# Conditioned sequence mixing, mixture-of-experts FFN layers and a quantised tail

A Trainium2 kernel in raw Bass, and a series of changes to it. Each change is traced through the code, then its result is given.

Each engine runs its own instruction stream, and hand-counted semaphores order every hand-over between them. Setup takes four batches of four channel tiles: ScalarE and VectorE form gated activations in `sg`, and ScalarE and GpSimd split them into high and low halves `Z[0]` and `Z[1]`. FFN units then stream weights through two `raw` slots, split them the same way into `W`, and TensorE multiplies three high/low products per tile, into the `hbk` banks for hidden values and the `obk` banks for outputs. Routed experts run as eight pairs in `expert_pair`, with weight quantisation and the three later layers' ratios interleaved. A pipelined tail handles the last FFN layers, keeping five tiles at stages A to E in one pass.

## The inputs

The reference program's inputs, by name, type and shape:

~~~text
x: float32 [4, 512, 512]
fside_BxSxS_0: float32 [4, 512, 512]
cond_512: float32 [4, 128]
L0_cond_w: float32 [512]
L0_cond_u: float32 [512]
L0_ffn_w_router: float32 [512, 16]
L0_ffn_we1: float32 [16, 512, 256]
L0_ffn_we3: float32 [16, 512, 256]
L0_ffn_we2: float32 [16, 256, 512]
L0_ffn_ws1: float32 [512, 1024]
L0_ffn_ws3: float32 [512, 1024]
L0_ffn_ws2: float32 [1024, 512]
L1_cond_w: float32 [512]
L1_cond_u: float32 [512]
L1_ffn_w_router: float32 [512, 128]
L1_ffn_w_gate: float32 [512, 2048]
L1_ffn_w_up: float32 [512, 2048]
L1_ffn_w_down: float32 [256, 512]
L1_ffn_amplitudes: float32 [128, 8, 2]
L1_ffn_expert_scale: float32 [128]
L1_ffn_shared_w_gate: float32 [512, 512]
L1_ffn_shared_w_up: float32 [512, 512]
L1_ffn_shared_w_down: float32 [512, 512]
L2_cond_w: float32 [512]
L2_cond_u: float32 [512]
L2_ffn_w1: float32 [2048, 512]
L2_ffn_b1: float32 [2048]
L2_ffn_w2: float32 [512, 2048]
L2_ffn_b2: float32 [512]
L3_cond_w: float32 [512]
L3_cond_u: float32 [512]
L3_ffn_w_gate: float32 [2048, 512]
L3_ffn_w_up: float32 [2048, 512]
L3_ffn_w_down: float32 [512, 2048]
~~~

## The kernel

This version passes the check below. Parts that the changes do not touch are left out, as marked.

~~~python
import concourse.bass as bass
from concourse import mybir
F32 = mybir.dt.float32
F32R = mybir.dt.float32r
BF16 = mybir.dt.bfloat16
FP8 = mybir.dt.float8e4
U32 = mybir.dt.uint32
ALU = mybir.AluOpType
ACT = mybir.ActivationFunctionType
AX = mybir.AxisListType
RADD = bass.bass_isa.ReduceOp.add
P = 128
D = 512
C = D // P
NB = 4
S = 512
T = NB * S
Q = S // P
E0, K0 = 16, 4
E1, KB, K1 = 128, 8, 4
HU = 256
F = 2048
SHARED0 = 1024 // HU
SHARED1 = 512 // HU
BLOCK = 32
MAGIC = 12582912.0
EXPONENT = 0x7F800000
TINY = 2.0 ** -120
CW_SLOTS = 2
def at_least(engine, sem, value):
    if not (isinstance(value, int) and value <= 0):
        engine.wait_ge(sem, value)
def alone(engine, passed):
    engine.nop().then_inc(passed, 1)
def adaln_ffn_kernel(nc, A, out):
# ... lines 36 to 46 left out
    def sem(name):
        return nc.alloc_semaphore(name)
    def dram(name, shape, dt):
        return nc.dram_tensor(name, shape, dt).ap()
# ... lines 51 to 59 left out
    XT = sb("XT", [P, C, T], F32)
# ... lines 61 to 70 left out
    Z = [sb("Zh", [P, C, T], F32R), sb("Zl", [P, C, T], F32R)]
    w1_at = place[0] + 2 * 6 * 2 * HU * 4
    W = [[sb(f"W{u}{p}", [P, 6, 2 * HU], F32R) for p in "hl"] for u in range(2)]
    raw = [sb(f"raw{u}", [P, 2, 2 * HU], F32) for u in range(2)]
    g_at = place[0]
    G = [[sb(f"G{u}{p}", [P, 2, S], F32R) for p in "hl"] for u in range(2)]
# ... lines 77 to 119 left out
    RW = [ax("RWh", [P, C, P], F32R), ax("RWl", [P, C, P], F32R)]
# ... lines 121 to 177 left out
    bank = [nc.alloc_psum_tensor(f"bank{i}", [P, 512], F32) for i in range(8)]
# ... lines 179 to 297 left out
    s_xc = sem("s_xc")
    N0 = 4 * (SHARED0 + E0)
    U1 = SHARED0 + E0
    UK = U1 + SHARED1
    NK = 4 * UK
    NOUT = NK
    UD = UK + KB
    PQK = 3 * UK
    PQD = PQK + 2 * KB
    def w_parts(pool):
        w1, w3, w2 = pool
        a = w1.rearrange("(c p) h -> p c h", p=P)
        b = w3.rearrange("(c p) h -> p c h", p=P)
        parts = [[(slice(0, HU), a[:, 2 * r:2 * r + 2, :]), (slice(HU, 2 * HU), b[:, 2 * r:2 * r + 2, :])]
                 for r in range(2)]
        if w2 is not None:
            w = w2.rearrange("(m p) d -> p m d", p=P)
            parts.append([(0, w[:, 0:1, :]), (1, w[:, 1:2, :])])
        return parts
    def shared0_pool(u):
        return (A["L0_ffn_ws1"][:, u * HU:(u + 1) * HU], A["L0_ffn_ws3"][:, u * HU:(u + 1) * HU],
                A["L0_ffn_ws2"][u * HU:(u + 1) * HU, :])
# ... lines 320 to 328 left out
    ALONG = {0: [("mx", "gate", 0)], 1: [("mx", "gate", 1)], 2: [("abs", "w1", 0), ("abs", "w1", 1)],
             3: [("mx", "up", 0)], 4: [("mx", "up", 1)], 5: [("mx", "down", 0)],
             6: [("abs", "w2", 0), ("abs", "w2", 1)], 7: [("mx", "down", 1)]}
    ALONG_FLAT = [x for s in range(8) for x in ALONG[s]]
    N_MX = sum(x[0] == "mx" for x in ALONG_FLAT)
    N_AB = len(ALONG_FLAT) - N_MX
    LAYS = {0: 0, 1: 1, 2: 2, 4: 3, 5: 4, 6: 5}
    MXD = 10
    HALF_PAIRS = KB // 4
    bz_t, bx, bh, bg, bu, bo, bq = bank[0], bank[1], bank[2:4], bank[4], bank[5], bank[6], bank[7]
    NT = T // P
    HC = F // D
    HH = F // 2
    HT = HH // P
    ALLX = 4 * (NOUT + 4)
    CA, CB, CC = 4, 3, 3
    def passes(engine, body):
        def stages(t):
            return "".join(s for s, lag in zip("ABCDE", (-1, 0, 1, 2, 3)) if 0 <= t - lag < NT)
# ... lines 348 to 352 left out
        for t in range(NT - 3, NT + 3):
            body(t, t % 2, stages(t))
    def tile_x(i):
        return XT[:, :, bass.ds(i * P, P)]
    def chan(t):
        return t[:, :].rearrange("p (c k) -> p c k", k=P)
    blk = lambda t: t.rearrange("p (n k) -> p n k", k=BLOCK)
    wide_blk = lambda t, n: t.rearrange("p (n o) -> p n o", o=1).to_broadcast([P, n, BLOCK])
    NZ, NI = D // BLOCK, F // BLOCK
    def tail_sp(sp):
# ... lines 363 to 379 left out
        for t in range(-1, NT + 3):
# ... lines 381 to 386 left out
            if t >= 3:
                e = t - 3
                sp.wait_ge(s_yo, e + 1)
                sp.dma_start(out[e // Q, (e % Q) * P:(e % Q + 1) * P, :].rearrange("p (c k) -> p c k", k=P),
                             XT[:, :, e * P:(e + 1) * P]).then_inc(s_out, 16)
        sp.wait_ge(s_out, 16 * NT)
    def tail_dve(v):
        v.wait_ge(s_x, ALLX)
        v.memset(magic[:, :], MAGIC).then_inc(s_mg, 1)
        def body(t, slot, stages):
            a, i, c, d, e = t + 1, t, t - 1, t - 2, t - 3
# ... lines 398 to 406 left out
            def gelu_max(k):
                v.wait_ge(s_ge, HC * i + k + 1)
                v.tensor_reduce(stB[:, 8 + k:9 + k], hh[:, k * D:(k + 1) * D], AX.X, ALU.max, apply_absolute_value=True).then_inc(s_hm, 1)
            if "B" in stages:
                for k in range(HC):
                    v.wait_ge(s_hp, HC * i + k + 1)
                    hk = hh[:, k * D:(k + 1) * D]
                    v.scalar_tensor_tensor(hk, bh[k % 2][:, :], sb2[:, 4:5], b1b[:, k * D:(k + 1) * D], ALU.mult, ALU.add).then_inc(s_hv, 1)
                    if k:
                        gelu_max(k - 1)
                gelu_max(HC - 1)
                v.wait_ge(s_hm, HC * i + HC)
                own_b(v.tensor_reduce(stB[:, 5:6], stB[:, 8:8 + HC], AX.X, ALU.max))
                own_b(v.tensor_scalar(stB[:, 5:6], stB[:, 5:6], 1e-5, 1.0 / 127.0, ALU.max, ALU.mult))
                v.reciprocal(stB[:, 12:13], stB[:, 5:6]).then_inc(s_hs, 1)
                own_b(v.tensor_scalar(stB[:, 7:8], stB[:, 5:6], wmean[:, 1:2], None, ALU.mult))
            if "A" in stages:
                v.wait_ge(s_t1, a + 1)
                own_a(v.tensor_reduce(sa[:, 0:1], bz_t[:, :], AX.X, ALU.max, apply_absolute_value=True))
                own_a(v.tensor_scalar(sa[:, 1:2], sa[:, 0:1], 1e-5, 1.0 / 127.0, ALU.max, ALU.mult))
                v.tensor_scalar(sa[:, 4:5], sa[:, 1:2], wmean[:, 0:1], None, ALU.mult)
                own_a(v.reciprocal(sa[:, 2:3], sa[:, 1:2]))
                own_a(v.tensor_scalar(tq[:, :], bz_t[:, :], sa[:, 2:3], MAGIC, ALU.mult, ALU.add))
                at_least(v, s_t3, a)
                v.tensor_scalar(qz[:, :], tq[:, :], MAGIC, 127.0, ALU.subtract, ALU.min).then_inc(s_qz, 1)
            for k in range(HC):
                if "D" in stages:
                    if k == 0:
                        at_least(v, s_i8, 2 * d)
                    v.wait_ge(s_sl3, HC * d + k + 1)
                    v.wait_ge(s_up, HC * d + k + 1)
                    v.tensor_tensor(it[:, k * D:(k + 1) * D], sl[k % 2][:, :], bu[:, :], ALU.mult).then_inc(s_gv, 1)
                if "C" in stages and k == 0:
                    v.wait_ge(s_sg3, c + 1)
                    v.wait_ge(s_t5, c + 1)
                    at_least(v, s_mzi, c)
                    v.tensor_tensor(z3[:, :], sgk[:, :], bx[:, :], ALU.mult).then_inc(s_z3, 1)
                    v.wait_ge(s_z3, c + 1)
                    own_c(v.tensor_reduce(bz[0][:, :], blk(z3[:, :]), AX.X, ALU.max, apply_absolute_value=True))
                    own_c(v.tensor_scalar(bz[1][:, :].bitcast(U32), bz[0][:, :].bitcast(U32), EXPONENT, None, ALU.bitwise_and))
                    at_least(v, s_mz, c)
                    own_c(v.tensor_scalar(bz[2][:, :], bz[1][:, :], TINY, 16.0, ALU.max, ALU.mult))
                    v.reciprocal(bz[3][:, :], bz[2][:, :]).then_inc(s_bz, 1)
                if "E" in stages and k == 0:
                    v.wait_ge(s_op3, e + 1)
                    v.tensor_tensor(tile_x(e), chan(bo), tile_x(e), ALU.add).then_inc(s_yo, 1)
                if "C" in stages and k == 2:
                    v.wait_ge(s_mzi, c + 1)
                    alone(v, s_passed["dve"])
                    v.tensor_scalar(mz8[:, :], mzi[:, :], 7.5 / 64, -7.5 / 64, ALU.min, ALU.max, saturate=False).then_inc(s_mz8, 1)
                if "B" in stages and k < 2:
                    part = slice(k * HH, (k + 1) * HH)
                    v.wait_ge(s_ht, 2 * i + k + 1)
                    at_least(v, s_t4, 2 * i)
                    v.tensor_scalar(qh[:, part], hh[:, part], MAGIC, 127.0, ALU.subtract, ALU.min).then_inc(s_qh, 1)
                if "D" in stages and k % 2:
                    part, blocks = slice(k // 2 * HH, (k // 2 + 1) * HH), slice(k // 2 * NI // 2, (k // 2 + 1) * NI // 2)
                    v.wait_ge(s_gv, HC * d + k + 1)
                    v.tensor_reduce(bi[0][:, blocks], blk(it[:, part]), AX.X, ALU.max, apply_absolute_value=True).then_inc(s_m3, 1)
            if "D" in stages:
                v.wait_ge(s_m3, 5 * d + 2)
                at_least(v, s_ibg, d)
                v.tensor_scalar(bi[1][:, :].bitcast(U32), bi[0][:, :].bitcast(U32), EXPONENT, None, ALU.bitwise_and).then_inc(s_m3, 1)
                v.wait_ge(s_m3, 5 * d + 3)
                v.tensor_scalar(bi[2][:, :], bi[1][:, :], TINY, 16.0, ALU.max, ALU.mult).then_inc(s_m3, 1)
                v.wait_ge(s_m3, 5 * d + 4)
                v.reciprocal(bi[3][:, :], bi[2][:, :]).then_inc(s_m3, 1)
                v.wait_ge(s_m3, 5 * d + 5)
                v.tensor_tensor(blk(it[:, 0:HH]), blk(it[:, 0:HH]), wide_blk(bi[3][:, 0:NI // 2], NI // 2), ALU.mult).then_inc(s_iu, 1)
                v.wait_ge(s_iu, d + 1)
                for u in range(2):
# ... lines 478 to 481 left out
                    alone(v, s_passed["dve"])
                    v.tensor_scalar(i8[:, part], it[:, part], 7.5 / 64, -7.5 / 64, ALU.min, ALU.max, saturate=False).then_inc(s_i8, 1)
                    if u == 0:
                        v.wait_ge(s_i8, 2 * d + 1)
# ... lines 486 to 666 left out
    def _(sp):
        vec = lambda name: A[name].rearrange("(c p) -> p c", p=P)
        with nc.allow_non_contiguous_dma("channel tables, once"):
            sp.dma_start(condb[:, :], A["cond_512"].rearrange("(o b) k -> o (b k)", o=1).to_broadcast([P, NB * P])).then_inc(s_small, 16)
            for l in range(4):
                sp.dma_start(wv_in[:, l, :], vec(f"L{l}_cond_w")).then_inc(s_small, 16)
                sp.dma_start(uv_in[:, l, :], vec(f"L{l}_cond_u")).then_inc(s_small, 16)
        def portion(parts, r, q, slot):
            at_least(sp, s_wlo, q - 1)
            if not isinstance(q, int):
                alone(sp, s_passed["sp"])
            for where, src in parts[r]:
                dst = raw[slot][:, where:where + 1, :] if isinstance(where, int) else raw[slot][:, :, where]
                sp.dma_start(dst, src).then_inc(s_raw[slot], 16)
        def unit(pool, q0, slot0, n=3):
            parts = w_parts(pool)
            for r in range(n):
                portion(parts, r, q0 + r, (slot0 + r) % 2)
# ... lines 685 to 692 left out
        for b in range(NB):
            for i in range(C * b, C * (b + 1)):
                sp.wait_ge(s_fev, i + 1)
                sp.dma_start(ft[i], kt[i % 2][:, :]).then_inc(s_fst[i % 2], 16)
            if b + 2 < NB:
                load_batch(b + 2)
            if b == 1:
                portion(w_parts(shared0_pool(0)), 2, 2, 0)
        for u in range(1, 3):
            unit(shared0_pool(u), 3 * u, u % 2)
        sp.wait_ge(s_rat, NB * C)
        sp.wait_ge(s_z, NB * C)
        sp.wait_ge(s_fst[0], 16 * 8)
        sp.wait_ge(s_fst[1], 16 * 8)
        sp.dma_start(rw_raw[:, :, 0:E0], A["L0_ffn_w_router"].rearrange("(c p) e -> p c e", p=P)).then_inc(s_rwl, 16)
        unit(shared0_pool(3), 9, 1, 2)
        def expert_pool(e):
            pick = lambda w: w[bass.ds(e, 1)].rearrange("o d h -> (o d) h")
            return (pick(A["L0_ffn_we1"]), pick(A["L0_ffn_we3"]), pick(A["L0_ffn_we2"]))
        def store_cw(b):
            sp.wait_ge(s_rev[2], b + 1)
            for q in range(Q):
                sp.dma_start(cw_rows[:, b * S + q * P:b * S + (q + 1) * P], cwT[32 * q:32 * q + E0, 0:P]).then_inc(s_cst, 16)
        portion(w_parts(shared0_pool(3)), 2, 11, 1)
        store_cw(0)
# ... lines 718 to 724 left out
        def along(j, s8):
            first = sum(len(ALONG[s]) for s in range(s8))
            for k, (kind, name, a) in enumerate(ALONG[s8]):
                idx = first + k
                n_mx = sum(x[0] == "mx" for x in ALONG_FLAT[:idx])
                at_least(sp, s_wq, N_MX * j + n_mx)
                alone(sp, s_passed["sp"])
                at_least(sp, s_ab, N_AB * j + idx - n_mx)
                alone(sp, s_passed["sp"])
                sp.dma_start(wt[:, :], w_rows[name].rearrange("(i p) f -> i p f", p=P)[bass.ds(2 * j + a, 1)].rearrange("o p f -> (o p) f")).then_inc(s_wt, 16)
                if kind == "mx":
                    sp.wait_ge(s_wq, N_MX * j + n_mx + 1)
                    alone(sp, s_passed["sp"])
                    sp.dma_start(w_to[name].rearrange("(i p) f -> i p f", p=P)[bass.ds(2 * j + a, 1)].rearrange("o p f -> (o p) f"), wo[:, :]).then_inc(s_wst, 16)
# ... lines 739 to 748 left out
        cw_load(cw_rows, 0, 0, 16, 0)
        def expert_pair(j, last):
            for s8 in range(8):
                if s8 in (0, 4):
                    a = s8 // 4
                    at_least(sp, s_gm, 13 + 6 * j + 3 * a)
                    sp.dma_start(kt[a][:, :], ft[bass.ds(2 * j + a, 1)].rearrange("o p f -> (o p) f")).then_inc(s_kt[a], 16)
                nj, par, tt = j + (s8 + 1) // 8, (s8 + 1) % 8 // 4, (s8 + 1) % 4
                if tt < 3 and not (last and s8 == 7):
                    pool = shared1_pool(0) if last and par == 1 else expert_pool(2 * nj + par + 1)
                    portion(w_parts(pool), tt, 15 + 6 * nj + 3 * par + tt, (15 + 3 * par + tt) % 2)
                ahead_cw(cw_rows, 16, j, s8, last)
                if s8 - 1 in LAYS:
                    k = LAYS[s8 - 1]
                    sp.wait_ge(s_rat, NB * C + 6 * j + k + 1)
                    sp.dma_start(ratios[k % 3, bass.ds(2 * j + k // 3, 1)].rearrange("o p f -> (o p) f"), ro[k % 2][:, :]).then_inc(s_rst[k % 2], 16)
                along(j, s8)
        expert_pair(0, False)
        with sp.Fori(1, E0 // 2 - 1) as j:
            expert_pair(j, False)
        expert_pair(E0 // 2 - 1, True)
        sp.wait_ge(s_rst[0], 16 * 24)
        sp.wait_ge(s_rst[1], 16 * 24)
        def load_ratios1(lo, hi):
            for i in range(lo, hi):
# ... lines 774 to 783 left out
        portion(second, 2, q0 + 2, q0 % 2)
        sp.wait_ge(s_z, 2 * NB * C)
        sp.wait_ge(s_kt[0], 16 * 8)
        sp.dma_start(rw_raw[:, :, :], A["L1_ffn_w_router"].rearrange("(c p) e -> p c e", p=P)).then_inc(s_rwl, 16)
# ... lines 788 to 798 left out
        cw_load(ck_rows, 0, 0, NK, 0)
        def base_pair(j, last, name, first):
            for s8 in range(8):
                ahead_cw(ck_rows, NK, j, s8, last)
# ... lines 803 to 812 left out
                sp.wait_ge(s_wq, 48 + 8 * j + s8)
                alone(sp, s_passed["sp"])
                sp.dma_start(wt[:, :], view(w_rows[name])).then_inc(s_wt, 16)
                sp.wait_ge(s_wq, 48 + 8 * j + s8 + 1)
                alone(sp, s_passed["sp"])
                sp.dma_start(view(w_to[name]), wo[:, :]).then_inc(s_wst, 16)
        with sp.Fori(0, HALF_PAIRS) as j:
            base_pair(j, False, "w1", 0)
        base_pair(HALF_PAIRS, False, "w2", HALF_PAIRS)
        sp.wait_ge(s_wst, 16 * (48 + 8 * (HALF_PAIRS + 1)))
        sp.dma_start_transpose(w1T[:, :, :], wq1).then_inc(s_wT, 16)
        sp.dma_start(b1b[:, :], A["L2_ffn_b1"].rearrange("(o f) -> o f", o=1).to_broadcast([P, F])).then_inc(s_tb, 16)
        base_pair(HALF_PAIRS + 1, True, "w2", HALF_PAIRS)
        tail_sp(sp)
    def lay_dve(v, s, p, l, i, buf, ek, ekv):
        one = lambda t: t[:, l, bass.ds(i, 1)]
        v.wait_ge(s_ek, p + 1)
        at_least(v, s_euk, s)
        v.tensor_scalar(uk[:, :], buf[:, :], one(ub), 30.0, ALU.add, ALU.min).then_inc(s_uk, 1)
        v.wait_ge(s_ekv, p + 1)
        at_least(v, s_nd, 2 * s)
        keep = one(dec).to_broadcast([P, S])
        v.tensor_tensor_scan(nf[:, :], keep, ekv[:, :], 0.0, ALU.mult, ALU.add)
        v.tensor_tensor_scan(back[:, S - 1::-1], keep, ekv[:, S - 1::-1], 0.0, ALU.mult, ALU.add).then_inc(s_lay, 1)
        v.wait_ge(s_lay, 4 * s + 1)
        v.scalar_tensor_tensor(nf[:, :], back[:, 1:S + 1], one(dec), nf[:, :], ALU.mult, ALU.add).then_inc(s_lay, 1)
        v.tensor_tensor_scan(df[:, :], keep, ek[:, :], 0.0, ALU.mult, ALU.add)
        v.wait_ge(s_lay, 4 * s + 2)
        v.tensor_tensor_scan(back[:, S - 1::-1], keep, ek[:, S - 1::-1], 0.0, ALU.mult, ALU.add).then_inc(s_lay, 1)
        v.wait_ge(s_lay, 4 * s + 3)
        v.scalar_tensor_tensor(df[:, :], back[:, 1:S + 1], one(dec), df[:, :], ALU.mult, ALU.add).then_inc(s_lay, 1)
    def ratio_dve(v, s, i, dst):
        v.wait_ge(s_nd, 2 * s + 2)
        v.wait_ge(s_euk, s + 1)
        v.tensor_scalar(euk[:, :], euk[:, :], 1e-8, None, ALU.max).then_inc(s_dd, 1)
        v.wait_ge(s_dd, 2 * s + 1)
        v.reciprocal(uk[:, :], euk[:, :]).then_inc(s_dd, 1)
        v.wait_ge(s_dd, 2 * s + 2)
        v.scalar_tensor_tensor(dst, eukv[:, :], ncb[:, bass.ds(i, 1)], uk[:, :], ALU.mult, ALU.mult).then_inc(s_rat, 1)
    @block.vector
    def _(v):
# ... lines 854 to 872 left out
        def setup_batch(b, last):
            for c in range(C):
                i = C * b + c
                if not (last and c == C - 1):
                    clamp(i + 1, (c + 1) % 2)
                if not (isinstance(i, int) and i == 0):
                    ratio_dve(v, i - 1, i - 1, ro[(c + 1) % 2][:, :])
                    v.wait_ge(s_rat, i)
                    z_mul(i - 1, (c + 1) % 2, ro[(c + 1) % 2][:, :])
                lay_dve(v, i, i, 0, i, kt[c % 2], eks[c % 2], ekvs[c % 2])
# ... lines 883 to 898 left out
        def add_out(n, tt):
            for d in range(C):
                v.wait_ge(s_o, 4 * n + d + 1)
                xt = XT[:, d, tt * S:(tt + 1) * S]
                v.tensor_tensor(xt, xt, obk[d][:, :], ALU.add).then_inc(s_x, 1)
        def step(n, tt, scale, cnt=None, out=True):
            for m in range(2):
                gate(n, m, scale, None if cnt is None else 2 * cnt + m + 1)
            if out:
                add_out(n - 1, (tt - 1) % 4)
        def shared_units(u0, nu, scale, first, more=None):
            for u in range(nu):
                for tt in range(4):
                    step(4 * (u0 + u) + tt, tt, scale, out=not (first and u == 0 and tt == 0))
                    if more is not None:
                        more(4 * u + tt)
# ... lines 915 to 980 left out
        def mx_tile(w, mxn):
# ... lines 982 to 1000 left out
            v.tensor_tensor(blocks(wo), blocks(wv), wide(sc), ALU.mult).then_inc(s_wq, 1)
        def expert_pair(j):
            for s8 in range(8):
                par, tt = s8 // 4, s8 % 4
# ... lines 1005 to 1011 left out
                if s8 in (0, 4):
                    a = s8 // 4
                    v.wait_ge(s_kt[a], 16 * (j + 1))
                    v.wait_ge(s_rat, 16 + 6 * j + 3 * a)
                    v.tensor_scalar(uk[:, :], kt[a][:, :], 30.0, None, ALU.min).then_inc(s_kc, 1)
                gate(n, 1, None, 2 * cnt + 2)
                if s8 in LAYS:
# ... lines 1019 to 1022 left out
                add_out(n - 1, (tt - 1) % 4)
                first = sum(len(ALONG[s]) for s in range(s8))
                for k, (kind, _name, _a) in enumerate(ALONG[s8]):
                    if kind == "mx":
                        n_mx = sum(x[0] == "mx" for x in ALONG_FLAT[:first + k])
                        mx_tile(10 * j + first + k, N_MX * j + n_mx)
        expert_pair(0)
        with v.Fori(1, E0 // 2) as j:
            expert_pair(j)
        add_out(N0 - 1, 3)
        v.wait_ge(s_ab, 32)
        v.tensor_reduce(absall[:, :], abssum[:, :, :], AX.X, ALU.add).then_inc(s_ws, 1)
        v.wait_ge(s_wsg, 1)
        v.tensor_scalar(wmean[:, :], absall[:, :], 1.0 / (F * D), 1e-5, ALU.mult, ALU.max).then_inc(s_ws, 1)
        v.wait_ge(s_ws, 2)
        v.reciprocal(wscale[:, :], wmean[:, :]).then_inc(s_ws, 1)
        v.wait_ge(s_ws, 3)
        def z_batch(b):
            for i in range(b * C, (b + 1) * C):
                v.wait_ge(s_rld[i % 2], 16 * (i // 2 + 1))
                v.wait_ge(s_zs, i + 1)
                z = zs[i % C][:, :]
                v.tensor_tensor(z, z, ro[i % 2][:, :], ALU.mult).then_inc(s_zm, 1)
# ... lines 1046 to 1053 left out
        def base_pair(j, which):
            for s8 in range(8):
# ... lines 1056 to 1058 left out
                for m in range(2):
                    gate(n, m, None, 2 * cnt + m + 1)
                    v.wait_ge(s_g, 2 * n + m + 1)
                    st = Ssum[:, m, tt * S:(tt + 1) * S]
                    v.tensor_tensor(st, st, sg[m][:, :], ALU.add).then_inc(s_sadd, 1)
                v.wait_ge(s_wt, 16 * (80 + 8 * j + s8 + 1))
                base = MXD * 48 + 2 * (8 * j + s8)
# ... lines 1066 to 1082 left out
    def _(a):
# ... lines 1084 to 1090 left out
        def split_hi(q, half, slot, par, rows, free):
            a.wait_ge(s_raw[slot], 32 * (half + 1))
            for sem_, val in free:
                at_least(a, sem_, val)
            a.activation(W[par][0][:, rows:rows + 2, :], raw[slot][:, :, :], ACT.Copy).then_inc(s_whi, 1)
        def z_hi(zi, par, dst):
            a.wait_ge(s_zm, zi + 1)
            a.activation(dst, sg[par][:, :], ACT.Copy).then_inc(s_zh, 1)
        def zt(t, c, b):
            return t[:, c, bass.ds(b * S, S)]
        def begin(b, c):
            i = C * b + c
            a.wait_ge(s_tr, 8 * b + c + 1)
            at_least(a, s_fst[c % 2], 16 * (2 * b + c // 2))
            if not (isinstance(i, int) and i < 2):
                a.wait_ge(s_gm, i - 1)
            a.activation(kt[c % 2][:, :], hbk[c // 2][c % 2][:, :], ACT.Copy).then_inc(s_fev, 1)
            a.wait_ge(s_kc, i + 1)
            a.activation(eks[c % 2][:, :], eks[c % 2][:, :], ACT.Exp).then_inc(s_ek, 1)
        def setup_batch(b, last):
            for c in range(C):
                i = C * b + c
                if c < C - 1:
                    begin(b, c + 1)
                elif not last:
                    begin(b + 1, 0)
                a.wait_ge(s_uk, i + 1)
                a.activation(euk[:, :], uk[:, :], ACT.Exp).then_inc(s_euk, 1)
                a.wait_ge(s_tr, 8 * b + 4 + c + 1)
                a.activation(zt(XT, c, b), obk[c][:, :], ACT.Copy).then_inc(s_xev, 1)
                if not (isinstance(i, int) and i < 2):
                    a.wait_ge(s_z, i - 1)
                a.wait_ge(s_xev, i + 1)
                alone(a, s_passed["act"])
                a.activation(sg[c % 2][:, :], zt(XT, c, b), ACT.Sigmoid).then_inc(s_sgm, 1)
                if not (isinstance(i, int) and i == 0):
                    cz, bz_ = ((c - 1), b) if c else (C - 1, b - 1)
                    z_hi(i - 1, (c + 1) % 2, zt(Z[0], cz, bz_))
        begin(0, 0)
        setup_batch(0, False)
        for r in range(2):
            split_hi(r, 0, r, 0, 2 * r, [])
        with a.Fori(1, NB - 1) as b:
            setup_batch(b, False)
        split_hi(2, 1, 0, 0, 4, [])
        setup_batch(NB - 1, True)
        z_hi(NB * C - 1, 1, zt(Z[0], C - 1, NB - 1))
        a.wait_ge(s_z, NB * C)
        def half(n, m, sg_free, g_par=None):
            a.wait_ge(s_h, 2 * n + m + 1)
            at_least(a, *sg_free)
            a.activation(sg[m][:, :], hbk[m][0][:, :], ACT.Silu).then_inc(s_silu, 1)
            if g_par is not None:
                a.wait_ge(s_g, 2 * n + m + 1)
                at_least(a, s_o, 4 * n - 4)
                a.activation(G[g_par][0][:, m, :], sg[m][:, :], ACT.Copy).then_inc(s_gh, 1)
        def portion(U, par, r, q, half_, free_n=None):
            free = [(s_h, 8 * (U - 1))] if r < 2 else [(s_o, 16 * (U - 1))]
            split_hi(q, half_, (q if isinstance(q, int) else free_n) % 2, par, 2 * r, free)
        def out_step(n, g_par):
            for m in range(2):
                half(n, m, (s_gl, 2 * n - 2 + m + 1), g_par)
        def router(layer, E):
            if layer:
                a.wait_ge(s_rwl, 16 * 4)
                a.activation(amp[:, :, :], amp[:, :, :], ACT.Square).then_inc(s_mixa, 1)
            for b in range(NB):
                a.wait_ge(s_rp[0], NB * layer + b + 1)
                a.activation(lgT[b][:, :], hbk[b // 2][b % 2][:, :], ACT.Copy).then_inc(s_rev[0], 1)
            for b in range(NB):
                a.wait_ge(s_lgs, NB * layer + b + 1)
                a.activation(prb[b][:, :, 0:E], prb[b][:, :, 0:E], ACT.Exp).then_inc(s_pex, 1)
# ... lines 1163 to 1169 left out
        def mixed_out(b):
            a.wait_ge(s_rp[3], b + 1)
            if b:
                a.wait_ge(s_cst, 16 * (NB * Q + b))
            a.activation(ckT[:, :], obk[2 if b < NB - 1 else 1][0:KB, :], ACT.Copy).then_inc(s_rev[3], 1)
        def more_out(layer, k):
            if layer and 0 <= k - 2 < NB:
                mixed_out(k - 2)
            if 0 <= k - 1 < NB:
                chosen_out(layer, k - 1)
        def shared_units(u0, nu, more=None):
            for u in range(u0, u0 + nu):
                for tt in range(4):
                    out_step(4 * u + tt, tt % 2)
                    if more is not None:
                        more(4 * (u - u0) + tt)
                    if tt < 3:
                        q = 3 * (u + 1) + tt
                        if u + 1 >= UK:
                            if tt < 2:
                                q = PQK + tt
                                portion(u + 1, (u + 1) % 2, tt, q, q // 2)
                        else:
                            portion(u + 1, (u + 1) % 2, tt, q, q // 2)
# ... lines 1194 to 1196 left out
        def lay_act(s):
            a.wait_ge(s_uk, s + 1)
            a.activation(euk[:, :], uk[:, :], ACT.Exp).then_inc(s_euk, 1)
        def expert_pair(j):
            for s8 in range(8):
                par, tt = s8 // 4, s8 % 4
# ... lines 1203 to 1214 left out
                for k, (kind, name, t) in enumerate(ALONG[s8]):
                    if kind == "abs":
                        a.wait_ge(s_wt, 16 * (10 * j + first + k + 1))
                        col = abssum[:, 0 if name == "w1" else 1, bass.ds(2 * j + t, 1)]
                        alone(a, s_passed["act"])
                        a.activation(wt[:, :], wt[:, :], ACT.Abs, accum_out=col).then_inc(s_ab, 1)
        expert_pair(0)
        with a.Fori(1, E0 // 2) as j:
            expert_pair(j)
        def z_batch(b):
            a.wait_ge(s_x, 4 * (N0 - NB + b + 1))
            for c in range(C):
                i = b * C + c
                if b == 0:
                    a.wait_ge(s_rat, NB * C + 6 * E0 // 2)
                    a.wait_ge(s_nd, 2 * (NB * C + 6 * E0 // 2))
                at_least(a, s_z, NB * C + i - 3 if b else 0)
                a.activation(zs[c][:, :], zt(XT, c, b), ACT.Sigmoid).then_inc(s_zs, 1)
            for c in range(C):
                a.wait_ge(s_zm, NB * C + b * C + c + 1)
                a.activation(zt(Z[0], c, b), zs[c][:, :], ACT.Copy).then_inc(s_zh, 1)
        z_batch(0)
        z_batch(1)
# ... lines 1238 to 1242 left out
        def base_pair(j, last):
            for s8 in range(8):
                par, tt = s8 // 4, s8 % 4
                n = NK + 8 * j + s8
                for m in range(2):
                    cnt = 2 * (8 * j + s8) + m + 1 - 2
                    free = (s_sadd, cnt) if not (isinstance(cnt, int) and cnt <= 0) else (s_gl, 2 * NOUT)
                    if not isinstance(cnt, int) and s8 == 0:
                        a.wait_ge(s_gl, 2 * NOUT)
                    half(n, m, free)
                if tt < 2 and not (last and par == 1):
                    loc = PQK + 2 * par + 2 + tt
                    portion(UK + 2 * j + par + 1, (UK + par + 1) % 2, tt, 4 * j + loc, 2 * j + loc // 2, loc)
                elif tt == 0:
                    split_hi(PQD, PQD // 2, 0, 0, 4, [(s_o, 4 * NOUT)])
# ... lines 1258 to 1269 left out
    def _(g):
# ... lines 1271 to 1273 left out
        for t in (ident, identb):
            g.affine_select(out=t[:, :], in_=t[:, :], compare_op=ALU.not_equal, fill=1.0, base=0,
                            pattern=[[-1, P]], channel_multiplier=1).then_inc(s_id, 1)
        def ekv_of(p, buf, ek, ekv):
            g.wait_ge(s_ek, p + 1)
            g.tensor_tensor(ekv[:, :], ek[:, :], buf[:, :], ALU.mult).then_inc(s_ekv, 1)
        def lay(s, buf):
            g.wait_ge(s_euk, s + 1)
            g.tensor_tensor(eukv[:, :], euk[:, :], buf[:, :], ALU.mult).then_inc(s_gm, 1)
            g.wait_ge(s_lay, 4 * s + 2)
            g.wait_ge(s_gm, s + 1)
            g.tensor_tensor(eukv[:, :], nf[:, :], eukv[:, :], ALU.add).then_inc(s_nd, 1)
            g.wait_ge(s_lay, 4 * s + 4)
            g.tensor_tensor(euk[:, :], df[:, :], euk[:, :], ALU.add).then_inc(s_nd, 1)
        def z_lo(zi, par, dst, hi):
            g.wait_ge(s_zh, zi + 1)
            g.tensor_tensor(dst, sg[par][:, :], hi, ALU.subtract).then_inc(s_z, 1)
        def zt(t, c, b):
            return t[:, c, bass.ds(b * S, S)]
        def setup_batch(b, last):
            for c in range(C):
                i = C * b + c
                lay(i, kt[c % 2])
                if not (last and c == C - 1):
                    n = (c + 1) % 2
                    ekv_of(i + 1, kt[n], eks[n], ekvs[n])
                if not (isinstance(i, int) and i == 0):
                    cz, bz_ = ((c - 1), b) if c else (C - 1, b - 1)
                    z_lo(i - 1, (c + 1) % 2, zt(Z[1], cz, bz_), zt(Z[0], cz, bz_).bitcast(F32))
        def split_lo(q, slot, par, rows):
            g.wait_ge(s_whi, q + 1)
            g.tensor_tensor(W[par][1][:, rows:rows + 2, :], raw[slot][:, :, :],
                            W[par][0][:, rows:rows + 2, :].bitcast(F32), ALU.subtract).then_inc(s_wlo, 1)
        ekv_of(0, kt[0], eks[0], ekvs[0])
        setup_batch(0, False)
        for r in range(2):
            split_lo(r, r, 0, 2 * r)
        with g.Fori(1, NB - 1) as b:
            setup_batch(b, False)
        split_lo(2, 0, 0, 4)
        setup_batch(NB - 1, True)
        z_lo(NB * C - 1, 1, zt(Z[1], C - 1, NB - 1), zt(Z[0], C - 1, NB - 1).bitcast(F32))
        def lo(n, m, par):
            g.wait_ge(s_gh, 2 * n + m + 1)
            g.tensor_tensor(G[par][1][:, m, :], sg[m][:, :], G[par][0][:, m, :].bitcast(F32), ALU.subtract).then_inc(s_gl, 1)
        def weigh(n, m, slot, half_):
            g.wait_ge(s_silu, 2 * n + m + 1)
            g.wait_ge(s_cwb[slot], 16 * (half_ + 1))
            g.tensor_tensor(sg[m][:, :], sg[m][:, :], cwb[slot][:, :], ALU.mult).then_inc(s_scw, 1)
        def shared_units(u0, nu, more=None):
            for u in range(u0, u0 + nu):
                for tt in range(4):
                    for m in range(2):
                        lo(4 * u + tt, m, tt % 2)
                    if more is not None and u == u0 and tt < 2:
                        more(tt + 2)
                    q = 3 * (u + 1) + tt
                    if tt < (3 if u + 1 < UK else 2):
                        split_lo(q, q % 2, (u + 1) % 2, 2 * tt)
        shared_units(0, SHARED0)
        def expert_pair(j):
            for s8 in range(8):
                par, tt = s8 // 4, s8 % 4
                n = 16 + 8 * j + s8
                weigh(n, 0, s8 % 2, 4 * j + s8 // 2)
                lo(n, 0, s8 % 2)
                if s8 in (0, 4):
                    ekv_of(16 + 2 * j + s8 // 4, kt[s8 // 4], ek, ekv)
                weigh(n, 1, s8 % 2, 4 * j + s8 // 2)
                lo(n, 1, s8 % 2)
                if tt < 3:
                    loc = 15 + 3 * par + tt
                    split_lo(6 * j + loc, loc % 2, (5 + par) % 2, 2 * tt)
                if s8 in LAYS:
                    lay(16 + 6 * j + LAYS[s8], kt[LAYS[s8] // 3])
        expert_pair(0)
        with g.Fori(1, E0 // 2) as j:
            expert_pair(j)
        g.wait_ge(s_ws, 1)
        g.partition_all_reduce(absall[:, :], absall[:, :], P, RADD).then_inc(s_wsg, 1)
        def z_batch(b):
            for c in range(C):
                g.wait_ge(s_zh, NB * C + b * C + c + 1)
                g.tensor_tensor(zt(Z[1], c, b), zs[c][:, :], zt(Z[0], c, b).bitcast(F32), ALU.subtract).then_inc(s_z, 1)
        z_batch(0)
        z_batch(1)
        shared_units(U1, SHARED1, z_batch)
        def base_pair(j, last):
            for s8 in range(8):
                par, tt = s8 // 4, s8 % 4
                n = NK + 8 * j + s8
                for m in range(2):
                    weigh(n, m, s8 % 2, 32 + 4 * j + s8 // 2)
                if tt < 2 and not (last and par == 1):
                    loc = PQK + 2 * par + 2 + tt
                    split_lo(4 * j + loc, loc % 2, (UK + par + 1) % 2, 2 * tt)
                elif tt == 0:
                    split_lo(PQD, 0, 0, 4)
        with g.Fori(0, KB // 2 - 1) as j:
            base_pair(j, False)
        base_pair(KB // 2 - 1, True)
        for tt in range(4):
            g.wait_ge(s_sh, tt + 1)
            r = 2 * (tt % 2)
            g.tensor_tensor(W[1][1][:, r:r + 2, :], Ssum[:, :, tt * S:(tt + 1) * S],
                            W[1][0][:, r:r + 2, :].bitcast(F32), ALU.subtract).then_inc(s_sl, 1)
        tail_pool(g)
    PASSES = ((0, 0), (0, 1), (1, 0))
    @block.tensor
    def _(pe):
        pe.wait_ge(s_id, 4)
        def setup_batch(b):
            for kind in range(2):
                pe.wait_ge(s_nat[kind], 16 * (b + 1))
                for c in range(C):
                    at_least(pe, (s_fev, s_xev)[kind], 4 * (b - 1) + c + 1 if isinstance(b, int) else 4 * b - 3 + c)
                    dst = (hbk[c // 2][c % 2], obk[c])[kind]
                    for q in range(Q):
                        mm = pe.transpose(dst[:, q * P:(q + 1) * P], nat[kind][:, q, c * P:(c + 1) * P], ident[:, :])
                    mm.then_inc(s_tr, 1)
# ... lines 1394 to 1396 left out
        def hidden(n, par, tt, q=None, z=None):
            if q is not None:
                pe.wait_ge(s_whi, q + 2)
                pe.wait_ge(s_wlo, q + 2)
            if z is not None:
                pe.wait_ge(s_z, z)
            for m in range(2):
                at_least(pe, s_g, 2 * n + m - 1)
                for k in range(2):
                    last = None
                    for c in range(C):
                        for w, act in PASSES:
                            last = pe.matmul(hbk[m][k][:, :], W[par][w][:, c, k * HU + m * P:k * HU + (m + 1) * P],
                                             Z[act][:, c, tt * S:(tt + 1) * S], start=(c == 0 and (w, act) == PASSES[0]),
                                             stop=(c == C - 1 and (w, act) == PASSES[-1]))
                last.then_inc(s_h, 1)
        def outputs(o, n, par, g_par, q=None):
            if q is not None:
                pe.wait_ge(s_wlo, q + 3)
            pe.wait_ge(s_gl, 2 * n + 2)
            for d in range(C):
                at_least(pe, s_x, 4 * (o - 1) + d + 1 if isinstance(o, int) else 4 * o - 3 + d)
                for m in range(2):
                    for w, act in PASSES:
                        mm = pe.matmul(obk[d][:, :], W[par][w][:, 4 + m, d * P:(d + 1) * P], G[g_par][act][:, m, :],
                                       start=(m == 0 and (w, act) == PASSES[0]), stop=(m == 1 and (w, act) == PASSES[-1]))
                mm.then_inc(s_o, 1)
        def step(n, par, tt, q_this, q_prev, z=None, out=True, between=None):
            hidden(n, par, tt, q_this if tt == 0 else None, z)
            if between is not None:
                between(n)
            if out:
                p_prev = par if tt else 1 - par
                outputs(n - 1, n - 1, p_prev, (tt - 1) % 2, (q_this if tt == 1 else None))
        def shared_units(u0, nu, first, z0, layer=None):
            for u in range(u0, u0 + nu):
                for tt in range(4):
                    z = z0 + C * (tt + 1) if first and u == u0 else None
                    k = 4 * (u - u0) + tt
                    step(4 * u + tt, u % 2, tt, 3 * u, None, z, out=not (first and u == u0 and tt == 0),
                         between=None if layer is None else (lambda n: more_out(layer, k, n)))
        def router(layer, n):
            pe.wait_ge(s_rw, layer + 1)
            pe.wait_ge(s_g, 2 * n)
            for b in range(NB):
                for c in range(C):
                    for w, act in PASSES:
                        mm = pe.matmul(hbk[b // 2][b % 2][:, :], RW[w][:, c, :], Z[act][:, c, b * S:(b + 1) * S],
                                       start=(c == 0 and (w, act) == PASSES[0]), stop=(c == C - 1 and (w, act) == PASSES[-1]))
                mm.then_inc(s_rp[0], 1)
            for b in range(NB):
                pe.wait_ge(s_rev[0], NB * layer + b + 1)
                for q in range(Q):
                    mm = pe.transpose(hbk[b // 2][b % 2][:, q * P:(q + 1) * P], lgT[b][:, q * P:(q + 1) * P], ident[:, :])
                mm.then_inc(s_rp[1], 1)
            pe.wait_ge(s_lgs, NB * (layer + 1))
# ... lines 1453 to 1460 left out
        def mix_chosen(b, dst):
            pe.wait_ge(s_rev[2], NB + b + 1)
            pe.wait_ge(s_mix, 1)
            pe.matmul(dst[0:KB, :], mixn[:, :], cwT[:, :], start=True, stop=True).then_inc(s_rp[3], 1)
        def more_out(layer, k, n):
            pe.wait_ge(s_x, 4 * (n - 1))
# ... lines 1467 to 1475 left out
        shared_units(0, 2, True, 0)
        router(0, 8)
        shared_units(2, 2, False, 0, 0)
        def expert_pair(j):
            for s8 in range(8):
                par, tt = s8 // 4, s8 % 4
                step(16 + 8 * j + s8, par, tt, 12 + 6 * j + 3 * par, None)
        expert_pair(0)
        with pe.Fori(1, E0 // 2) as j:
            expert_pair(j)
        outputs(N0 - 1, N0 - 1, 1, 1)
        shared_units(U1, 1, True, NB * C)
        router(1, 4 * (U1 + 1))
        shared_units(U1 + 1, 1, False, 0, 1)
        outputs(NOUT - 1, NOUT - 1, 1, 1)
        more_out(1, NB, NOUT + 1)
        mix_chosen(NB - 1, obk[1])
        pe.wait_ge(s_rev[3], NB)
        def base_pair(j):
            for s8 in range(8):
                par, tt = s8 // 4, s8 % 4
                hidden(NK + 8 * j + s8, par, tt, PQK + 4 * j + 2 * par if tt == 0 else None)
        with pe.Fori(0, KB // 2) as j:
            base_pair(j)
        pe.wait_ge(s_wlo, PQD + 1)
        for tt in range(4):
            pe.wait_ge(s_sl, tt + 1)
            o = NOUT + tt
            for d in range(C):
# ... lines 1505 to 1513 left out
def kernel(**inputs):
# ... lines 1515 to 1520 left out
    for name in sorted(inputs):
        a = _np.ascontiguousarray(inputs[name])
        arrays[f"in_{name}_dram"] = a
        args[name] = nc.dram_tensor(f"in_{name}_dram", a.shape, _mybir.dt.from_np(a.dtype), kind="ExternalInput").ap()
    out = nc.dram_tensor("out_0_dram", (NB, S, D), F32, kind="ExternalOutput").ap()
# ... lines 1526 to 1529 left out
~~~

## The check

Each version is built for the chip and then run in the instruction-level simulator with its race detector on. The run must end, and the outputs must be finite and agree with the reference within bounds. A version can fail by a data race (a PSUM bank conflict among them), a semaphore race, a deadlock, NaN or inf, wrong values, a read of memory that it has not written, or a refusal by the build. The simulator fills memory that was never written with NaN and refuses most reads of bytes that still belong to an earlier tile.

## Change 1, to the kernel above

This one passes the check and is taken as given; some later changes start from it.

~~~diff
--- before.py
+++ after.py
@@ -429,6 +429,20 @@
                 own_a(v.tensor_scalar(tq[:, :], bz_t[:, :], sa[:, 2:3], MAGIC, ALU.mult, ALU.add))
                 at_least(v, s_t3, a)
                 v.tensor_scalar(qz[:, :], tq[:, :], MAGIC, 127.0, ALU.subtract, ALU.min).then_inc(s_qz, 1)
+            if "C" in stages:
+                v.wait_ge(s_sg3, c + 1)
+                v.wait_ge(s_t5, c + 1)
+                at_least(v, s_mzi, c)
+                v.tensor_tensor(z3[:, :], sgk[:, :], bx[:, :], ALU.mult).then_inc(s_z3, 1)
+                v.wait_ge(s_z3, c + 1)
+                own_c(v.tensor_reduce(bz[0][:, :], blk(z3[:, :]), AX.X, ALU.max, apply_absolute_value=True))
+                own_c(v.tensor_scalar(bz[1][:, :].bitcast(U32), bz[0][:, :].bitcast(U32), EXPONENT, None, ALU.bitwise_and))
+                at_least(v, s_mz, c)
+                own_c(v.tensor_scalar(bz[2][:, :], bz[1][:, :], TINY, 16.0, ALU.max, ALU.mult))
+                v.reciprocal(bz[3][:, :], bz[2][:, :]).then_inc(s_bz, 1)
+            if "E" in stages:
+                v.wait_ge(s_op3, e + 1)
+                v.tensor_tensor(tile_x(e), chan(bo), tile_x(e), ALU.add).then_inc(s_yo, 1)
             for k in range(HC):
                 if "D" in stages:
                     if k == 0:
@@ -436,21 +450,7 @@
                     v.wait_ge(s_sl3, HC * d + k + 1)
                     v.wait_ge(s_up, HC * d + k + 1)
                     v.tensor_tensor(it[:, k * D:(k + 1) * D], sl[k % 2][:, :], bu[:, :], ALU.mult).then_inc(s_gv, 1)
-                if "C" in stages and k == 0:
-                    v.wait_ge(s_sg3, c + 1)
-                    v.wait_ge(s_t5, c + 1)
-                    at_least(v, s_mzi, c)
-                    v.tensor_tensor(z3[:, :], sgk[:, :], bx[:, :], ALU.mult).then_inc(s_z3, 1)
-                    v.wait_ge(s_z3, c + 1)
-                    own_c(v.tensor_reduce(bz[0][:, :], blk(z3[:, :]), AX.X, ALU.max, apply_absolute_value=True))
-                    own_c(v.tensor_scalar(bz[1][:, :].bitcast(U32), bz[0][:, :].bitcast(U32), EXPONENT, None, ALU.bitwise_and))
-                    at_least(v, s_mz, c)
-                    own_c(v.tensor_scalar(bz[2][:, :], bz[1][:, :], TINY, 16.0, ALU.max, ALU.mult))
-                    v.reciprocal(bz[3][:, :], bz[2][:, :]).then_inc(s_bz, 1)
-                if "E" in stages and k == 0:
-                    v.wait_ge(s_op3, e + 1)
-                    v.tensor_tensor(tile_x(e), chan(bo), tile_x(e), ALU.add).then_inc(s_yo, 1)
-                if "C" in stages and k == 2:
+                if "C" in stages and k == 1:
                     v.wait_ge(s_mzi, c + 1)
                     alone(v, s_passed["dve"])
                     v.tensor_scalar(mz8[:, :], mzi[:, :], 7.5 / 64, -7.5 / 64, ALU.min, ALU.max, saturate=False).then_inc(s_mz8, 1)
~~~

## Change 2, on top of change 1

~~~diff
--- before.py
+++ after.py
@@ -335,6 +335,8 @@
     LAYS = {0: 0, 1: 1, 2: 2, 4: 3, 5: 4, 6: 5}
     MXD = 10
     HALF_PAIRS = KB // 4
+    def loops(engine, n):
+        return engine.Fori(0, n)
     bz_t, bx, bh, bg, bu, bo, bq = bank[0], bank[1], bank[2:4], bank[4], bank[5], bank[6], bank[7]
     NT = T // P
     HC = F // D
@@ -696,8 +698,7 @@
                 sp.dma_start(ft[i], kt[i % 2][:, :]).then_inc(s_fst[i % 2], 16)
             if b + 2 < NB:
                 load_batch(b + 2)
-            if b == 1:
-                portion(w_parts(shared0_pool(0)), 2, 2, 0)
+        portion(w_parts(shared0_pool(0)), 2, 2, 0)
         for u in range(1, 3):
             unit(shared0_pool(u), 3 * u, u % 2)
         sp.wait_ge(s_rat, NB * C)
@@ -763,8 +764,7 @@
                     sp.wait_ge(s_rat, NB * C + 6 * j + k + 1)
                     sp.dma_start(ratios[k % 3, bass.ds(2 * j + k // 3, 1)].rearrange("o p f -> (o p) f"), ro[k % 2][:, :]).then_inc(s_rst[k % 2], 16)
                 along(j, s8)
-        expert_pair(0, False)
-        with sp.Fori(1, E0 // 2 - 1) as j:
+        with loops(sp, E0 // 2 - 1) as j:
             expert_pair(j, False)
         expert_pair(E0 // 2 - 1, True)
         sp.wait_ge(s_rst[0], 16 * 24)
@@ -816,7 +816,7 @@
                 sp.wait_ge(s_wq, 48 + 8 * j + s8 + 1)
                 alone(sp, s_passed["sp"])
                 sp.dma_start(view(w_to[name]), wo[:, :]).then_inc(s_wst, 16)
-        with sp.Fori(0, HALF_PAIRS) as j:
+        with loops(sp, HALF_PAIRS) as j:
             base_pair(j, False, "w1", 0)
         base_pair(HALF_PAIRS, False, "w2", HALF_PAIRS)
         sp.wait_ge(s_wst, 16 * (48 + 8 * (HALF_PAIRS + 1)))
@@ -1026,8 +1026,7 @@
                     if kind == "mx":
                         n_mx = sum(x[0] == "mx" for x in ALONG_FLAT[:first + k])
                         mx_tile(10 * j + first + k, N_MX * j + n_mx)
-        expert_pair(0)
-        with v.Fori(1, E0 // 2) as j:
+        with loops(v, E0 // 2) as j:
             expert_pair(j)
         add_out(N0 - 1, 3)
         v.wait_ge(s_ab, 32)
@@ -1128,14 +1127,12 @@
                     z_hi(i - 1, (c + 1) % 2, zt(Z[0], cz, bz_))
         begin(0, 0)
         setup_batch(0, False)
-        for r in range(2):
-            split_hi(r, 0, r, 0, 2 * r, [])
         with a.Fori(1, NB - 1) as b:
             setup_batch(b, False)
-        split_hi(2, 1, 0, 0, 4, [])
         setup_batch(NB - 1, True)
         z_hi(NB * C - 1, 1, zt(Z[0], C - 1, NB - 1))
-        a.wait_ge(s_z, NB * C)
+        for r in range(3):
+            split_hi(r, r // 2, r % 2, 0, 2 * r, [])
         def half(n, m, sg_free, g_par=None):
             a.wait_ge(s_h, 2 * n + m + 1)
             at_least(a, *sg_free)
@@ -1150,6 +1147,7 @@
         def out_step(n, g_par):
             for m in range(2):
                 half(n, m, (s_gl, 2 * n - 2 + m + 1), g_par)
+        ln = [0]
         def router(layer, E):
             if layer:
                 a.wait_ge(s_rwl, 16 * 4)
@@ -1218,8 +1216,7 @@
                         col = abssum[:, 0 if name == "w1" else 1, bass.ds(2 * j + t, 1)]
                         alone(a, s_passed["act"])
                         a.activation(wt[:, :], wt[:, :], ACT.Abs, accum_out=col).then_inc(s_ab, 1)
-        expert_pair(0)
-        with a.Fori(1, E0 // 2) as j:
+        with loops(a, E0 // 2) as j:
             expert_pair(j)
         def z_batch(b):
             a.wait_ge(s_x, 4 * (N0 - NB + b + 1))
@@ -1300,19 +1297,18 @@
                 if not (isinstance(i, int) and i == 0):
                     cz, bz_ = ((c - 1), b) if c else (C - 1, b - 1)
                     z_lo(i - 1, (c + 1) % 2, zt(Z[1], cz, bz_), zt(Z[0], cz, bz_).bitcast(F32))
+        ekv_of(0, kt[0], eks[0], ekvs[0])
+        setup_batch(0, False)
+        with g.Fori(1, NB - 1) as b:
+            setup_batch(b, False)
+        setup_batch(NB - 1, True)
+        z_lo(NB * C - 1, 1, zt(Z[1], C - 1, NB - 1), zt(Z[0], C - 1, NB - 1).bitcast(F32))
         def split_lo(q, slot, par, rows):
             g.wait_ge(s_whi, q + 1)
             g.tensor_tensor(W[par][1][:, rows:rows + 2, :], raw[slot][:, :, :],
                             W[par][0][:, rows:rows + 2, :].bitcast(F32), ALU.subtract).then_inc(s_wlo, 1)
-        ekv_of(0, kt[0], eks[0], ekvs[0])
-        setup_batch(0, False)
-        for r in range(2):
-            split_lo(r, r, 0, 2 * r)
-        with g.Fori(1, NB - 1) as b:
-            setup_batch(b, False)
-        split_lo(2, 0, 0, 4)
-        setup_batch(NB - 1, True)
-        z_lo(NB * C - 1, 1, zt(Z[1], C - 1, NB - 1), zt(Z[0], C - 1, NB - 1).bitcast(F32))
+        for r in range(3):
+            split_lo(r, r % 2, 0, 2 * r)
         def lo(n, m, par):
             g.wait_ge(s_gh, 2 * n + m + 1)
             g.tensor_tensor(G[par][1][:, m, :], sg[m][:, :], G[par][0][:, m, :].bitcast(F32), ALU.subtract).then_inc(s_gl, 1)
@@ -1480,8 +1476,7 @@
             for s8 in range(8):
                 par, tt = s8 // 4, s8 % 4
                 step(16 + 8 * j + s8, par, tt, 12 + 6 * j + 3 * par, None)
-        expert_pair(0)
-        with pe.Fori(1, E0 // 2) as j:
+        with loops(pe, E0 // 2) as j:
             expert_pair(j)
         outputs(N0 - 1, N0 - 1, 1, 1)
         shared_units(U1, 1, True, NB * C)
@@ -1495,7 +1490,7 @@
             for s8 in range(8):
                 par, tt = s8 // 4, s8 % 4
                 hidden(NK + 8 * j + s8, par, tt, PQK + 4 * j + 2 * par if tt == 0 else None)
-        with pe.Fori(0, KB // 2) as j:
+        with loops(pe, KB // 2) as j:
             base_pair(j)
         pe.wait_ge(s_wlo, PQD + 1)
         for tt in range(4):
~~~

The change folds the peeled expert pairs, except GpSimd's, into loops from zero, places the first unit's weight splits and third-portion load after setup, and deletes ScalarE's `s_z` wait. Two things are to be checked: whether `portion` can get its `s_wlo` count at its new place without a circular wait, and whether the remaining waits order `z_lo`'s reads of `sg` before `half` writes it.

`portion(w_parts(shared0_pool(0)), 2, 2, 0)` awaits `s_wlo` at 1. It stands behind the loop in which SP stores all 16 `ft` tiles and calls `load_batch(b + 2)` for batches 2 and 3. ScalarE's `begin` asks at most 16 × 7 = 112 of `s_fst`, and those stores give 128 per parity. After setup, `split_hi(0)` needs `s_raw[0]` at 32, and `split_lo(0)` needs `s_whi` at 1 and brings `s_wlo` to 1. SP's two DMAs then take `s_raw[0]` to 64 for `split_hi(2)`. The chain closes no circle.

GpSimd's last setup reads of `sg` are `z_lo(14)` from `sg[0]` and `z_lo(15)` from `sg[1]`, with the `split_lo` calls queued behind. `hidden` for n = 0 needs `s_wlo` at 2, and `half(0, 0)` needs the `s_h` of those matmuls. Each Q7 core finishes its share of one instruction before the next, and an instruction completes only when all eight cores are done, so the increment of `split_lo(1)` follows both reads.

The engines keep eight expert pairs: seven trips and a call on SP, a call and seven trips on GpSimd, eight trips elsewhere.

Verdict: it passes the check.

Result: the version passed the check.

## Change 3, on top of change 1

~~~diff
--- before.py
+++ after.py
@@ -763,8 +763,7 @@
                     sp.wait_ge(s_rat, NB * C + 6 * j + k + 1)
                     sp.dma_start(ratios[k % 3, bass.ds(2 * j + k // 3, 1)].rearrange("o p f -> (o p) f"), ro[k % 2][:, :]).then_inc(s_rst[k % 2], 16)
                 along(j, s8)
-        expert_pair(0, False)
-        with sp.Fori(1, E0 // 2 - 1) as j:
+        with sp.Fori(0, E0 // 2 - 1) as j:
             expert_pair(j, False)
         expert_pair(E0 // 2 - 1, True)
         sp.wait_ge(s_rst[0], 16 * 24)
@@ -1026,8 +1025,7 @@
                     if kind == "mx":
                         n_mx = sum(x[0] == "mx" for x in ALONG_FLAT[:first + k])
                         mx_tile(10 * j + first + k, N_MX * j + n_mx)
-        expert_pair(0)
-        with v.Fori(1, E0 // 2) as j:
+        with v.Fori(0, E0 // 2) as j:
             expert_pair(j)
         add_out(N0 - 1, 3)
         v.wait_ge(s_ab, 32)
@@ -1135,7 +1133,6 @@
         split_hi(2, 1, 0, 0, 4, [])
         setup_batch(NB - 1, True)
         z_hi(NB * C - 1, 1, zt(Z[0], C - 1, NB - 1))
-        a.wait_ge(s_z, NB * C)
         def half(n, m, sg_free, g_par=None):
             a.wait_ge(s_h, 2 * n + m + 1)
             at_least(a, *sg_free)
@@ -1218,8 +1215,7 @@
                         col = abssum[:, 0 if name == "w1" else 1, bass.ds(2 * j + t, 1)]
                         alone(a, s_passed["act"])
                         a.activation(wt[:, :], wt[:, :], ACT.Abs, accum_out=col).then_inc(s_ab, 1)
-        expert_pair(0)
-        with a.Fori(1, E0 // 2) as j:
+        with a.Fori(0, E0 // 2) as j:
             expert_pair(j)
         def z_batch(b):
             a.wait_ge(s_x, 4 * (N0 - NB + b + 1))
@@ -1346,8 +1342,7 @@
                     split_lo(6 * j + loc, loc % 2, (5 + par) % 2, 2 * tt)
                 if s8 in LAYS:
                     lay(16 + 6 * j + LAYS[s8], kt[LAYS[s8] // 3])
-        expert_pair(0)
-        with g.Fori(1, E0 // 2) as j:
+        with g.Fori(0, E0 // 2) as j:
             expert_pair(j)
         g.wait_ge(s_ws, 1)
         g.partition_all_reduce(absall[:, :], absall[:, :], P, RADD).then_inc(s_wsg, 1)
@@ -1480,8 +1475,7 @@
             for s8 in range(8):
                 par, tt = s8 // 4, s8 % 4
                 step(16 + 8 * j + s8, par, tt, 12 + 6 * j + 3 * par, None)
-        expert_pair(0)
-        with pe.Fori(1, E0 // 2) as j:
+        with pe.Fori(0, E0 // 2) as j:
             expert_pair(j)
         outputs(N0 - 1, N0 - 1, 1, 1)
         shared_units(U1, 1, True, NB * C)
~~~

The change folds the peeled first `expert_pair` into each engine's loop, now starting at zero, and removes ScalarE's `a.wait_ge(s_z, NB * C)` after setup. Two things are to be checked: whether the first pass with a register `j` waits for the same counts as the unrolled call, and whether the waits left before `half` order its writes to `sg` after `z_lo`'s last reads.

In `along`, the first register counts on `s_wq` and `s_ab` are 6 × 0 + 0 and 4 × 0 + 0, and a wait for zero passes like the skipped one. `outputs` asks `4 * o - 3 + d` of `s_x`, the number of its integer form. SP makes seven trips and one call, the others eight trips. This place holds.

GpSimd reads `sg[0]` in `z_lo(14)`, whose `s_z` increment is the fifteenth. ScalarE's setup awaits `s_z` only to `i - 1`, 14 at i = 15. `ratio_dve` for tile 15 awaits `s_nd` at 32 from `lay(15)`, queued before `z_lo(14)`. In `half(0, 0)` the `s_gl` count is -1 and skipped, so only `s_h` at 1 precedes the Silu write to `sg[0]`. Those matmuls need `s_z` at 4 and `s_wlo` at 2, and `split_lo(1)` stands before GpSimd's batches 1 to 3.

Nothing orders that write after the read by `z_lo(14)`. `half(0, 1)` has the same fault on `sg[1]` against `z_lo(15)`, but comes later in ScalarE's queue.

Verdict: it fails with a data race.

Result: the version failed with a data race.

~~~text
RaceCondition: Single-core race (core 0)
WRITE(sg0_74) without proper synchronization with prior op READ(sg0_74) which is Pool instruction #91, but this WRITE is only synchronized with Pool instructions through #90.
Prior Instruction I-7454 :  PL TensorTensor wait:S[s_zh]>=15 out=[dt.float32r@Zl_60_set+5632:[[8192, 128], [1, 512]]] in=[dt.float32@sg0_74_set:[[512, 128], [1, 512]], dt.float32@Zh_59_set+5632:[[8192, 128], [1, 512]]] op=AluOpType.subtract  update:S[s_z]++1
Current Instruction I-5494 : ACT Activation wait:S[s_h]>=1 out=[dt.float32@sg0_74_set:[[512, 128], [1, 512]]] in=[dt.float32@bank0_set:[[512, 128], [1, 512]], 0, 1, 0] func=ActivationFunctionType.Silu  update:S[s_silu]++1
~~~

## Change 4, to the kernel above

~~~diff
--- before.py
+++ after.py
@@ -335,6 +335,8 @@
     LAYS = {0: 0, 1: 1, 2: 2, 4: 3, 5: 4, 6: 5}
     MXD = 10
     HALF_PAIRS = KB // 4
+    def loops(engine, n):
+        return engine.Fori(0, n)
     bz_t, bx, bh, bg, bu, bo, bq = bank[0], bank[1], bank[2:4], bank[4], bank[5], bank[6], bank[7]
     NT = T // P
     HC = F // D
@@ -763,8 +765,7 @@
                     sp.wait_ge(s_rat, NB * C + 6 * j + k + 1)
                     sp.dma_start(ratios[k % 3, bass.ds(2 * j + k // 3, 1)].rearrange("o p f -> (o p) f"), ro[k % 2][:, :]).then_inc(s_rst[k % 2], 16)
                 along(j, s8)
-        expert_pair(0, False)
-        with sp.Fori(1, E0 // 2 - 1) as j:
+        with sp.Fori(0, E0 // 2 - 1) as j:
             expert_pair(j, False)
         expert_pair(E0 // 2 - 1, True)
         sp.wait_ge(s_rst[0], 16 * 24)
@@ -1026,8 +1027,7 @@
                     if kind == "mx":
                         n_mx = sum(x[0] == "mx" for x in ALONG_FLAT[:first + k])
                         mx_tile(10 * j + first + k, N_MX * j + n_mx)
-        expert_pair(0)
-        with v.Fori(1, E0 // 2) as j:
+        with v.Fori(0, E0 // 2) as j:
             expert_pair(j)
         add_out(N0 - 1, 3)
         v.wait_ge(s_ab, 32)
@@ -1218,8 +1218,7 @@
                         col = abssum[:, 0 if name == "w1" else 1, bass.ds(2 * j + t, 1)]
                         alone(a, s_passed["act"])
                         a.activation(wt[:, :], wt[:, :], ACT.Abs, accum_out=col).then_inc(s_ab, 1)
-        expert_pair(0)
-        with a.Fori(1, E0 // 2) as j:
+        with a.Fori(0, E0 // 2) as j:
             expert_pair(j)
         def z_batch(b):
             a.wait_ge(s_x, 4 * (N0 - NB + b + 1))
@@ -1346,8 +1345,7 @@
                     split_lo(6 * j + loc, loc % 2, (5 + par) % 2, 2 * tt)
                 if s8 in LAYS:
                     lay(16 + 6 * j + LAYS[s8], kt[LAYS[s8] // 3])
-        expert_pair(0)
-        with g.Fori(1, E0 // 2) as j:
+        with g.Fori(0, E0 // 2) as j:
             expert_pair(j)
         g.wait_ge(s_ws, 1)
         g.partition_all_reduce(absall[:, :], absall[:, :], P, RADD).then_inc(s_wsg, 1)
@@ -1480,8 +1478,7 @@
             for s8 in range(8):
                 par, tt = s8 // 4, s8 % 4
                 step(16 + 8 * j + s8, par, tt, 12 + 6 * j + 3 * par, None)
-        expert_pair(0)
-        with pe.Fori(1, E0 // 2) as j:
+        with pe.Fori(0, E0 // 2) as j:
             expert_pair(j)
         outputs(N0 - 1, N0 - 1, 1, 1)
         shared_units(U1, 1, True, NB * C)
~~~

The change replaces the separate `expert_pair(0)` call on all five engines with a loop that starts at zero, and adds a helper `loops` that nothing calls. Two things are to be checked: whether waits that `at_least` skips for integer counts pass with a register `j` of zero, and whether guards in `expert_pair` and its helpers that test for an integer keep the first pass correct.

`ALONG` holds ten entries, so `N_MX` is 6 and `N_AB` is 4. At j = 0, `along` asks 0 of `s_wq` at its first entry and 0 of `s_ab` at its first three. An integer count skips these waits; a register count issues them, and a semaphore at zero already meets them. The other counts printed are positive in both forms: `s_gm` at 13 and 16, `s_wlo` at 15 or more in SP's `portion`, `s_g` at 31 or more in `hidden`, and `s_o` at 60 or more in `half`.

`outputs` chooses between `4 * (o - 1) + d + 1` and `4 * o - 3 + d`. Both give 57 for o = 15 and d = 0. SP's `portion` adds one `nop` when `q` is a register. Its slot is `(15 + 3 * par + tt) % 2` and GpSimd's is `loc % 2`; since `6 * j` is even, both equal the parity of `q`.

SP makes seven trips and then `expert_pair(E0 // 2 - 1, True)`, while the others make eight trips, so all engines still cover the same eight pairs in order. `loops` emits nothing.

Verdict: it passes the check.

Result: the version passed the check.
